# A change to a kernel

A Trainium2 kernel in raw Bass. Each change is traced through the code before it is run; then its result is given, and at the end why.

## The inputs

From the reference program:

~~~python
kernel_name = 'mk_gnn_resnorm_d1_gnn_r8_697fc6'
~~~

The reference program's inputs, by name, type and shape:

~~~text
x: float32 [6250, 256]
src: int32 [100000]
dst: int32 [100000]
L0_gnn_Wq: float32 [256, 256]
L0_gnn_bq: float32 [256]
L0_gnn_Wk: float32 [256, 256]
L0_gnn_bk: float32 [256]
L0_gnn_Wv: float32 [256, 256]
L0_gnn_bv: float32 [256]
L0_gnn_Wp: float32 [256, 256]
L0_gnn_bp: float32 [256]
L0_gnn_ln_g: float32 [256]
L0_gnn_ln_b: float32 [256]
L0_gnn_W1: float32 [1024, 256]
L0_gnn_b1: float32 [1024]
L0_gnn_W2: float32 [256, 1024]
L0_gnn_b2: float32 [256]
~~~

## The kernel

This version passes the check below. Parts that the changes do not touch are left out, as marked.

~~~python
import concourse.bass as bass
from concourse import mybir
from contextlib import ExitStack
P = 128
C, H = 256, 8
HD = C // H
HIDDEN = 4 * C
KC = C // P
FC = HIDDEN // P
ACC = C + H
TILES = 4
SLOTS = 8
HALF_TURN = SLOTS // 2
HALF = 16
WIN = 32
WINDOW_STARTS = (0, 10, 25, 41)
PAIR_TILES = 2 * TILES
# ... lines 18 to 26 left out
SB = 2 * P
X_SLOTS = 5
ST_SLOTS = 4
# ... lines 30 to 47 stand in the diff
    Q_UNITS = EARLY_Q + TURNS - 1
    Q_CHECKED = (PAIRS - 2) // 4
    ROWS = UNITS * SB
    KV_HALVES = sum(kv_halves(u) for u in range(UNITS))
    SUPERBLOCKS = -(-nodes // SB)
    FIRST_ROWS = nodes - (SUPERBLOCKS - 1) * SB
    WINDOWS = -(-nodes // P)
    CHECKED = PAIRS // 4
# ... lines 56 to 63 stand in the diff
    kv_dram = nc.dram_tensor("kv_rows", [KV_HALVES * P, 2 * C], f32).ap()
    q_dram = nc.dram_tensor("q_rows", [Q_UNITS * SB, C], f32).ap()
    agg_dram = nc.dram_tensor("agg_rows", [ROWS, ACC], f32).ap()
    ctx, early = ExitStack(), ExitStack()
    with ctx:
        def sb(name, shape, dt=f32, stack=ctx):
            return stack.enter_context(nc.sbuf_tensor(name, shape, dt))
        def sem(name):
            return ctx.enter_context(nc.semaphore(name))
        iota_row = sb("iota_row", [P, P])
        iota_col = sb("iota_col", [P, 1])
# ... lines 75 to 109 stand in the diff
        onehotT = sb("onehotT", [P, 4, 2 * P])
# ... lines 111 to 117 stand in the diff
        acc_sb = sb("acc_sb", [P, 4, ACC])
        agg_in = sb("agg_in", [P, 2, ACC])
# ... lines 120 to 127 left out
        hT = sb("hT", [P, KC, SB])
# ... lines 129 to 133 left out
        root = sb("root", [P, 4, 6])
        window_base = sb("window_base", [P, 1])
# ... lines 136 to 142 stand in the diff
        xT_parts = sb("xT_parts", [P, 2, 2, KC, SB], f32r, early)
        kv_out = sb("kv_out", [P, ST_SLOTS, 2, 2 * C], f32, early)
# ... lines 145 to 150 stand in the diff
        bank6 = ctx.enter_context(nc.psum_tensor("bank6", [P, 512], f32))
        bank7 = ctx.enter_context(nc.psum_tensor("bank7", [P, 512], f32))
        s_const = sem("constants_ready")
        s_ident = sem("ident_cleared")
        s_placer = sem("place_rows_ready")
# ... lines 156 to 162 stand in the diff
        s_w2 = sem("ffn2_weights_in")
        s_whi = sem("qkv_weights_hi")
        s_wlo = sem("qkv_weights_lo")
        s_bias = sem("bias_parts")
        s_lo = sem("bias_lo_row_in")
# ... lines 168 to 171 left out
        s_mm = sem("kv_projected")
# ... lines 173 to 185 left out
        s_tstart = sem("tile_starts_ready")
        s_start = sem("window_starts_ready")
# ... lines 188 to 193 stand in the diff
        s_qe = sem("q_rows_ready")
        s_prod = sem("prod_ready")
# ... lines 196 to 198 left out
        s_ev = sem("weighted_ready")
# ... lines 200 to 223 left out
        f_ev = sem("ffn1_biased")
# ... lines 225 to 254 left out
        s_gate_sp = sem("gate_sp")
        block = ctx.enter_context(nc.Block())
        def weight_part(t):
            return (slice(t, t + 1), slice(C, 3 * C)) if t < KC else (slice(0, KC), slice(0, C))
# ... lines 259 to 273 stand in the diff
                return TILES
            return sum((n // 2 * PAIR_TILES + 2 * t + n % 2) * P < EDGES for t in range(TILES))
        def pairs_needed(s):
            return min(4 * s + 3, PAIRS) if isinstance(s, int) else 4 * s + 3
        def general_tiles(eng, window_start=None, group_start=None, tile=None, window_end=None):
            with eng.Fori(0, WINDOWS) as w:
# ... lines 280 to 292 left out
        def on_general(eng, path):
            eng.wait_ge(s_flag, 1)
# ... lines 295 to 297 left out
        def gather_rows(rows, index):
            return nc.gpsimd.indirect_dma_start(
                out=rows, out_offset=None, in_=kv_dram,
                in_offset=bass.IndirectOffsetOnAxis(ap=index, axis=0))
# ... lines 302 to 309 left out
        def wv_transposes(bank=bank6):
            for a in range(2):
                for k in range(KC):
                    last = nc.tensor.transpose(bank[:, (a * KC + k) * P:(a * KC + k + 1) * P],
# ... lines 314 to 317 left out
        def bias_matmul(rows, col):
            cols = slice(col, col + rows.shape[1])
            nc.tensor.matmul(rows, one_rows[:], bias_rows[:, cols], start=True, stop=False)
        def out_projection():
            bias_matmul(bank6[:], 0)
            for a in range(2):
                for k in range(KC):
                    last = nc.tensor.matmul(bank6[:, a * C:(a + 1) * C],
# ... lines 326 to 332 left out
        def h_transposes():
            for k in range(KC):
                for a in range(2):
                    last = nc.tensor.transpose(bank7[:, k * SB + a * P:k * SB + (a + 1) * P],
                                               hn[:, a, k * P:(k + 1) * P], ident[:])
            return last
        def scale_hT():
            for k in range(KC):
                last = nc.scalar.activation(hT[:, k], bank7[:, k * SB:(k + 1) * SB], ACT.Identity,
                                            scale=lngb_sb[:, k, 0:1], bias=lngb_sb[:, k, 1:2])
            return last
        def ffn1_pair(pair, bank=bank7):
            for j in range(2):
                f = 2 * pair + j
                for k in range(KC):
                    last = nc.tensor.matmul(bank[:, j * SB:(j + 1) * SB],
# ... lines 349 to 351 left out
        def bias_pair(pair, bank=bank7):
            for j in range(2):
                f = 2 * pair + j
                last = nc.scalar.activation(hid[:, f], bank[:, j * SB:(j + 1) * SB], ACT.Identity,
# ... lines 356 to 359 left out
        def ffn2_part(fs, bank=bank6):
            if fs[0] == 0:
                bias_matmul(bank[:], 2 * C)
            for f in fs:
                for a in range(2):
                    last = nc.tensor.matmul(bank[:, a * C:(a + 1) * C], hid[:, f, a * P:(a + 1) * P],
# ... lines 366 to 370 left out
        def moments(tiles, step):
            rows = [(i, x2[:, i] if i < 2 else z[:, i - 2]) for i in range(tiles.start, tiles.stop)]
            step(*[nc.vector.bn_stats(stats[:, i], v) for i, v in rows])
            nc.vector.sem_inc(s_gate_dve, 1)
# ... lines 375 to 386 left out
        def scale_rows(to, rows, first, tiles=range(2)):
            for a in tiles:
                last = nc.scalar.activation(to[:, a], rows[:, a], ACT.Identity, scale=root[:, first + a, 0:1],
                                            bias=root[:, first + a, 5:6])
            return last
        def norm_rows(to, rows, first):
            for a in range(2):
                last = nc.vector.tensor_scalar(to[:, a], rows[:, a], mv[:, first + a, 0:1],
# ... lines 395 to 411 left out
        def _(sp):
# ... lines 413 to 421 left out
            def load_destination_rows(turn, t):
                cols = bass.ds(turn * (SLOTS * P) + t * (HALF_TURN * P), HALF_TURN * P)
                sp.dma_start(dst_rows[:, t], edge_dstT[:, cols]).then_inc(s_drow[t], 16)
# ... lines 425 to 427 left out
            load_weight(KC)
            sp.dma_start(bkv_sb[:], b_kv.broadcast_to([P, 2 * C])).then_inc(s_bq, 16)
            sp.dma_start(bq_sb[:], b_q.broadcast_to([P, C])).then_inc(s_bq, 16)
            for u in range(1, min(X_SLOTS, UNITS)):
# ... lines 432 to 437 stand in the diff
                load_destination_rows(0, t)
            for u in range(UNITS):
# ... lines 440 to 443 left out
                if u < EARLY_Q:
                    sp.wait_ge(s_qb, u + 1)
                    sp.dma_start(q_dram[u * SB:(u + 1) * SB, :].rearrange("(a p) n -> p a n", p=P), q_out[:, u])\
# ... lines 447 to 455 stand in the diff
            sp.wait_ge(s_qst, 16 * EARLY_Q)
            def pair_base(p):
                sp.sem_inc(s_gate_sp, 1)
                return sp.value_load(bases_sb[0:1, bass.ds(p, 1)], min_val=0, max_val=NODES - 1)
            def load_q_windows(p, slot):
# ... lines 461 to 463 left out
                for i in range(TILES):
                    sp.dma_start(qwin[WIN * i:WIN * (i + 1), slot], q_dram[bass.ds(base + WINDOW_STARTS[i], WIN), :])\
                        .then_inc(s_qwin[slot], 16)
            def load_next_rows(turn, t):
                sp.wait_ge(s_ohT, 4 * turn + 2 * t + 2)
                sp.sem_inc(s_gate_sp, 1)
# ... lines 470 to 477 stand in the diff
            def load_q_unit(turn):
                if exists(turn - 1, Q_UNITS - EARLY_Q):
                    sp.wait_ge(f_qm, turn)
                    sp.sem_inc(s_gate_sp, 1)
                sp.dma_start(xq_sb[:], xT[:, bass.ds((turn + EARLY_Q) * SB, SB)].rearrange("(k p) n -> p k n", p=P))\
                    .then_inc(f_xq, 16)
            def store_q_unit(turn):
                sp.wait_ge(f_qb, turn + 1)
                sp.sem_inc(s_gate_sp, 1)
                sp.dma_start(q_dram[bass.ds((turn + EARLY_Q) * SB, SB), :].rearrange("(a p) n -> p a n", p=P), q_next[:])\
                    .then_inc(f_qst, 16)
            def store_sums(p, slot):
                base = pair_base(p)
                sp.wait_ge(s_accc, p + 1)
                if exists(p - 1, PAIRS):
                    sp.sem_inc(s_gate_sp, 1)
                    sp.wait_ge(s_aggst, 16 * p)
                sp.sem_inc(s_gate_sp, 1)
# ... lines 496 to 504 stand in the diff
                if (turn, i) in ((0, 7), (1, 1)):
                    k = turn
                    sp.dma_start(w1_sb[:, k * HIDDEN:(k + 1) * HIDDEN], w1T[k * P:(k + 1) * P, :]).then_inc(s_w1, 16)
                if (turn, i) in ((1, 3), (1, 5)):
                    fs = slice((i // 4) * FC // 2 * P, (i // 4 + 1) * FC // 2 * P)
                    sp.dma_start(w2_sb[:, (i // 4) * FC // 2 * C:(i // 4 + 1) * FC // 2 * C]
                                 .rearrange("p (k n) -> p k n", k=FC // 2),
                                 w2T[fs, :].rearrange("(k p) n -> p k n", p=P)).then_inc(s_w2, 16)
            def load_node_sums(s):
                sp.wait_ge(s_aggst, 16 * pairs_needed(s))
                if exists(s - 1, SUPERBLOCKS):
                    sp.sem_inc(s_gate_sp, 1)
                    sp.wait_ge(f_wv, s)
                sp.sem_inc(s_gate_sp, 1)
                load_sums(s).then_inc(f_agg, 16)
            def load_node_x(s):
                if exists(s - 1, SUPERBLOCKS):
                    sp.wait_ge(f_xx, s)
                sp.sem_inc(s_gate_sp, 1)
                load_x(s).then_inc(f_x, 16)
            def load_last_x(s):
                sp.wait_ge(f_x, 16 * s)
                sp.wait_ge(f_qst, 16 * (Q_UNITS - EARLY_Q))
                sp.sem_inc(s_gate_sp, 1)
                load_x(s, q_next).then_inc(f_x, 16)
            def store_nodes(s):
                sp.wait_ge(f_out, s + 1)
                if exists(s - 1, SUPERBLOCKS):
                    sp.sem_inc(s_gate_sp, 1)
                    sp.wait_ge(f_st, 16 * s)
                sp.sem_inc(s_gate_sp, 1)
# ... lines 536 to 571 left out
            last = SUPERBLOCKS - 1
# ... lines 573 to 575 left out
            for a in range(2):
                sp.wait_ge(f_out, SUPERBLOCKS + a)
                first = (last - 1) * SB + FIRST_ROWS + a * P
                sp.dma_start(out[first:first + P, :], y_out[:, a]).then_inc(f_st, 16)
            sp.wait_ge(f_st, 16 * (SUPERBLOCKS + 1))
            def general():
                sp.sem_inc(g_turn, 1)
                def window(w):
                    sp.wait_ge(g_turn, w * (HALVES * HALF) + 1)
                    sp.sem_inc(s_gate_sp, 1)
                    sp.dma_start(qwin[:, 0], q_dram[bass.ds(w * P, P), :]).then_inc(g_q, 16)
                def group(n, g):
                    sp.wait_ge(g_turn, n * HALF + 1)
                    sp.sem_inc(s_gate_sp, 1)
                    sp.dma_start(src_sb[:, 0], edge_src[:, bass.ds(g * HALF, HALF)]).then_inc(g_src, 16)
                    sp.dma_start(g_dst_sb[:], edge_dst[:, bass.ds(g * HALF, HALF)]).then_inc(g_dst, 16)
                def store(w):
                    sp.wait_ge(g_turn, (w + 1) * (HALVES * HALF) + 1)
                    sp.sem_inc(s_gate_sp, 1)
                    sp.dma_start(agg_dram[bass.ds(w * P, P), :], acc_sb[:, 0]).then_inc(g_st, 16)
                    sp.wait_ge(g_st, 16 * (w + 1))
                    sp.sem_inc(s_gate_sp, 1)
                general_tiles(sp, window_start=window, group_start=group, window_end=store)
                def nodes(s):
                    if exists(s - 1, SUPERBLOCKS):
                        sp.wait_ge(g_out, 16 * s)
                        sp.sem_inc(s_gate_sp, 1)
# ... lines 603 to 605 left out
                    sp.sem_inc(s_gate_sp, 1)
# ... lines 607 to 611 left out
        def _(pool):
            nc.gpsimd.memset(ident[:], 0.0).then_inc(s_ident, 1)
# ... lines 614 to 625 left out
            for i in range(TILES):
# ... lines 627 to 630 left out
            nc.gpsimd.memset(one_rows[:].bitcast(f32), 1.0).then_inc(s_const, 1)
            pool.wait_ge(s_ident, 1)
# ... lines 633 to 638 stand in the diff
            def edges(turn, r, parity):
                for i in range(SLOTS):
                    n = SLOTS * turn + i
# ... lines 642 to 644 left out
                    if i % 4 == 0:
                        pool.wait_ge(s_src[buffer], 16 * (r + 1))
# ... lines 647 to 653 stand in the diff
            def general():
                def group(n, g):
                    pool.wait_ge(g_src, 16 * (n + 1))
                def tile(m, n, i):
                    pool.wait_ge(g_turn, m + 1)
                    pool.sem_inc(s_gate_pool, 1)
                    gather_rows(kv[:, 0, 0, :], src_sb[:, 0, i:i + 1]).then_inc(g_kv[i], 16)
# ... lines 661 to 663 left out
        def _(pe):
            def split_matmul(rows, terms):
                passes = [(l[i], r[j]) for i, j in ((0, 0), (0, 1), (1, 0)) for l, r in terms]
                for n, (lhsT, rhs) in enumerate(passes):
                    last = nc.tensor.matmul(rows, lhsT, rhs, start=(n == 0), stop=(n == len(passes) - 1))
                return last
            def first_rows(rows):
# ... lines 671 to 680 left out
                for k in range(KC):
                    last = nc.tensor.matmul(rows, x_lo[k], w_hi[k], start=False, stop=(k == KC - 1))
                return last
            for u in range(UNITS):
                if u:
                    pe.wait_ge(s_xlo, u + 1)
                for a in range(kv_halves(u)):
# ... lines 688 to 690 left out
                    if n == 0:
                        first_rows(quad[:, 0, :]).then_inc(s_mm, 1)
# ... lines 693 to 696 left out
                    ) for k in range(KC)]).then_inc(s_mm, 1)
# ... lines 698 to 701 left out
                if u == 0:
                    pe.wait_ge(s_whi, KC + 1)
                    pe.wait_ge(s_wlo, KC + 1)
                for a in range(2):
                    rows = (bank4, bank5)[u % 2][:, a * C:(a + 1) * C]
                    last = split_matmul(rows, [(
# ... lines 708 to 710 left out
                last.then_inc(s_qm, 1)
# ... lines 712 to 716 left out
            def q_rows(n, slot, p, uses):
                pe.wait_ge(s_qwin[slot // 2], 64 * uses)
                pe.wait_ge(s_ohT, p + 1)
# ... lines 720 to 722 left out
                for i in range(TILES):
                    rows = slice(WIN * i, WIN * (i + 1))
                    last = nc.tensor.matmul(quad[:, i, 0:C], onehotT[rows, slot // 2, cols], qwin[rows, slot // 2],
                                            start=True, stop=True)
                last.then_inc(s_qe, 1)
            def sums(n, slot, p):
                pe.wait_ge(s_ev, n + 1)
                if slot % 2 == 0 and exists(p - 1, PAIRS):
                    pe.wait_ge(s_accc, p)
                for i in range(TILES):
                    last = nc.tensor.matmul(bank4[WIN * i:WIN * (i + 1), 0:ACC],
                                            onehot[:, slot // 2, TILES * (slot % 2) + i, :], ev[:, slot % 4, i],
                                            start=(slot % 2 == 0 and (i > 0 or not exists(p - 1, PAIRS))),
                                            stop=(slot % 2 == 1), skip_group_check=(i == 0))
                last.then_inc(s_part, 1)
            def project_q(turn):
                pe.wait_ge(f_xq, 16 * (turn + 1))
                if exists(turn - 3, SUPERBLOCKS):
                    pe.wait_ge(f_z, turn - 2)
# ... lines 742 to 749 stand in the diff
                    pe.wait_ge(f_qb, s + 2)
                if exists(s - 2, SUPERBLOCKS):
                    pe.wait_ge(f_z, s - 1)
                wv_transposes().then_inc(f_wvT, 1)
            def project_out(s):
# ... lines 755 to 762 stand in the diff
                if exists(s - 1, SUPERBLOCKS):
                    pe.wait_ge(f_ev, 4 * s)
                h_transposes().then_inc(f_hTp, 1)
            def ffn1(s, pair):
                pe.wait_ge(f_hT, s + 1)
                if pair == 0 and isinstance(s, int) and s == 0:
                    pe.wait_ge(s_w1, 32)
                if pair > 0:
                    pe.wait_ge(f_ev, 4 * s + pair)
                ffn1_pair(pair).then_inc(f_f1, 1)
            def ffn2(s, part):
                if part == 0 and isinstance(s, int) and s == 0:
# ... lines 775 to 781 left out
                last = ffn2_part(F2_PARTS[part])
                if part == 2:
                    last.then_inc(f_f2, 1)
            def edges(turn, r, parity):
                for i in range(SLOTS):
# ... lines 787 to 793 left out
                    if exists(n - 2, BATCHES):
                        sums(n - 2, (i - 2) % SLOTS, 4 * turn + (i - 2) // 2)
# ... lines 796 to 800 left out
            def node_steps(turn, i):
# ... lines 802 to 807 stand in the diff
                    transpose_wv(turn - 1)
# ... lines 809 to 816 left out
            pe.wait_ge(s_kvb, KV_HALVES)
            pe.wait_ge(s_qb, EARLY_Q)
            pe.wait_ge(s_chk, 8)
# ... lines 820 to 826 stand in the diff
            pe.wait_ge(f_gelu, s - 1)
# ... lines 828 to 848 left out
            pe.wait_ge(s_ev, BATCHES)
# ... lines 850 to 859 left out
            def general():
                def tile(m, n, i):
                    pe.wait_ge(g_oh, m + 1)
                    nc.tensor.transpose(bank4[:, 0:P], g_onehot[:], ident[:]).then_inc(g_ohT, 1)
# ... lines 864 to 869 left out
                def window(w):
                    pe.wait_ge(g_q, 16 * (w + 1))
                    pe.sem_inc(s_gate_pe, 1)
# ... lines 873 to 890 left out
        def _(act):
            def x_high(u):
                act.wait_ge(s_x[u % X_SLOTS], 16 * (u // X_SLOTS + 1))
                if u >= 2:
                    act.wait_ge(s_mm, 2 * u - 2)
                    act.wait_ge(s_qm, min(u - 1, EARLY_Q))
                nc.scalar.activation(xT_parts[:, u % 2, 0], xT_sb[:, u % X_SLOTS], ACT.Copy).then_inc(s_xhi, 1)
            def weight_high(t):
                ks, cols = weight_part(t)
                act.wait_ge(s_w[t], 16)
                nc.scalar.activation(wqkv_sb[:, 0, ks, cols], wqkv_in[:, ks, cols], ACT.Copy).then_inc(s_whi, 1)
            weight_high(0)
            x_high(0)
            for t in range(1, KC + 1):
# ... lines 905 to 910 stand in the diff
                    act.wait_ge(s_ohT, p)
                nc.scalar.activation(distance[:], dst_rows[:, slot // 2, slot % 2 * 2 * P:(slot % 2 + 1) * 2 * P],
                                     ACT.Abs, bias=minus_start[:, bass.ds(p, 1)]).then_inc(s_dist, 1)
# ... lines 914 to 916 left out
                nc.scalar.activation(onehotT[:, slot], distance[:], ACT.Relu, scale=-1.0, bias=one_col[:])                    .then_inc(s_ohT, 1)
            def exponent(n, slot):
                act.wait_ge(s_clip, n + 1)
                if exists(n - 1, BATCHES):
                    act.wait_ge(s_ev, n)
                if exists(n - 4, BATCHES):
                    act.wait_ge(s_part, n - 3)
                first = EX_COL + slot % 2 * TILES * H
# ... lines 925 to 928 left out
            def stage(p, slot):
# ... lines 930 to 932 left out
                nc.scalar.activation(staged[:, slot % 2], bank4[:, 0:ACC], ACT.Copy).then_inc(s_stc, 1)
            def copy_sums(p, slot):
                act.wait_ge(s_mrg, p + 1)
                if exists(p - 4, PAIRS):
                    act.wait_ge(s_aggst, 16 * (p - 3))
# ... lines 938 to 946 stand in the diff
                    act.wait_ge(f_hTp, c)
# ... lines 948 to 963 left out
            def ffn1_bias(s, pair):
# ... lines 965 to 967 left out
                bias_pair(pair).then_inc(f_ev, 1)
            def gelu(s, fs=range(FC)):
                act.wait_ge(f_ev, 4 * s + 4)
# ... lines 971 to 973 left out
            def last_gelus(s):
                act.wait_ge(f_f2, s)
                for f in range(FC):
                    act.wait_ge(f_f1, 4 * s + f // 2 + 1)
                    nc.scalar.activation(hid[:, f], quad[:, (2, 3, 0, 1)[f // 2], f % 2 * SB:(f % 2 + 1) * SB],
# ... lines 979 to 986 stand in the diff
                    copy_wv(turn - 1)
# ... lines 988 to 1014 left out
            act.wait_ge(s_kvb, KV_HALVES)
            act.wait_ge(s_qb, EARLY_Q)
            act.wait_ge(s_const, 9)
            nc.scalar.activation(bank5[:, IOTA_COL:IOTA_COL + WIN], iota_row[:, 0:WIN], ACT.Copy).then_inc(s_iota, 1)
            act.wait_ge(s_start, 1)
            act.wait_ge(s_rise, 2)
# ... lines 1021 to 1026 stand in the diff
            act.wait_ge(f_y, s)
            copy_wvT(bank4).then_inc(f_wvTc, 1)
# ... lines 1029 to 1039 left out
            def general():
                def tile(m, n, i):
                    act.wait_ge(g_ohT, m + 1)
                    nc.scalar.activation(onehotT[:, 0, 0:P], bank4[:, 0:P], ACT.Copy).then_inc(g_ohTc, 1)
# ... lines 1044 to 1062 left out
        def _(dve):
            def x_low(u):
                dve.wait_ge(s_xhi, u + 1)
                nc.vector.tensor_tensor(xT_parts[:, u % 2, 1], xT_sb[:, u % X_SLOTS],
                                        xT_parts[:, u % 2, 0].bitcast(f32), ALU.subtract).then_inc(s_xlo, 1)
            def add_biases(u):
                for a in range(kv_halves(u)):
                    n = 2 * u + a
                    dve.wait_ge(s_mm, n + 1)
# ... lines 1072 to 1105 left out
            def check_step(k):
# ... lines 1107 to 1111 left out
                if k == 1:
# ... lines 1113 to 1117 left out
                    nc.vector.tensor_tensor(by_pair(dloc[:]), by_pair(dloc[:]),
                                            tile_start[:].rearrange("p h i -> p (h i)").unsqueeze(1)
                                            .broadcast_to([P, PAIRS, PAIR_TILES]), ALU.subtract).then_inc(s_dloc, 1)
                if k == 2:
                    nc.vector.tensor_scalar(minus_start[:], bases_sb[:, 0:PAIRS], place_row[:], -1.0,
                                            ALU.add, ALU.mult).then_inc(s_start, 1)
                    nc.vector.tensor_tensor(base_rise[:], bases_sb[:, 1:PAIRS + 1], bases_sb[:, 0:PAIRS],
                                            ALU.subtract).then_inc(s_rise, 1)
# ... lines 1126 to 1133 left out
                if k == 5:
                    nc.vector.tensor_tensor(by_pair(beyond[:]), over_tiles(bases_sb[:, 1:PAIRS + 1]),
                                            by_pair(dst_sb[:]), ALU.subtract)
                    nc.vector.memset(parts[:, 2], -float(NO_NODE)).then_inc(s_chk, 1)
# ... lines 1138 to 1161 left out
            def set_flag():
# ... lines 1163 to 1168 left out
                nc.vector.tensor_tensor(slack[:, PAIRS + CHECKED:PAIRS + CHECKED + Q_CHECKED], q_ends[:],
                                        bases_sb[0:1, 5:PAIRS:4], ALU.subtract).then_inc(s_chk, 1)
# ... lines 1171 to 1177 left out
            def weight_low(t):
                ks, cols = weight_part(t)
                dve.wait_ge(s_whi, t + 1)
                nc.vector.tensor_tensor(wqkv_sb[:, 1, ks, cols], wqkv_in[:, ks, cols],
                                        wqkv_sb[:, 0, ks, cols].bitcast(f32), ALU.subtract).then_inc(s_wlo, 1)
            weight_low(0)
            x_low(0)
            for t in range(1, KC + 1):
                weight_low(t)
            x_low(1)
            dve.wait_ge(s_bq, 32)
            for u in range(UNITS):
# ... lines 1190 to 1195 stand in the diff
            def onehots(p, slot):
                if exists(p - 1, PAIRS):
# ... lines 1198 to 1200 left out
                nc.vector.tensor_tensor(onehot[:, slot],
                                        dloc[:, bass.ds(p * PAIR_TILES, PAIR_TILES)].unsqueeze(2)
                                        .broadcast_to([P, PAIR_TILES, WIN]),
                                        bank5[:, IOTA_COL:IOTA_COL + WIN].unsqueeze(1)
# ... lines 1205 to 1211 stand in the diff
                nc.vector.tensor_tensor(prod[:, slot % 2].rearrange("p (i c) -> p i c", c=C), kv[:, slot, :, 0:C],
                                        quad[:, :, 0:C], ALU.mult).then_inc(s_prod, 1)
            def scores(n, slot):
# ... lines 1215 to 1217 left out
                nc.vector.tensor_reduce(score[:, slot % 2], prod[:, slot % 2].rearrange("p (h d) -> p h d", d=HD),
# ... lines 1219 to 1225 left out
            def weight(n, slot):
                dve.wait_ge(s_exp, n + 1)
                first = EX_COL + slot % 2 * TILES * H
                nc.vector.tensor_tensor(ev[:, slot % 4, :, 0:C].rearrange("p i (h d) -> p i h d", d=HD),
# ... lines 1230 to 1232 left out
                                        ALU.mult).then_inc(s_ev, 1)
# ... lines 1234 to 1264 left out
            def output(s, bank=bank6):
                dve.wait_ge(f_f2, s + 1)
                dve.wait_ge(f_xx, s + 1)
# ... lines 1268 to 1277 stand in the diff
                def step(*instructions):
# ... lines 1279 to 1294 left out
            def node_steps(turn, i):
                if i == 1 and exists(turn - 2, SUPERBLOCKS):
                    residual_twice(turn - 2)
                if i == 2 and exists(turn, Q_UNITS - EARLY_Q):
# ... lines 1299 to 1306 stand in the diff
                if i == 6 and exists(turn - 1, SUPERBLOCKS):
                    norm_roots(turn - 1)
            def edges(turn, r, parity):
                for i in range(SLOTS):
                    n = SLOTS * turn + i
                    if exists(n - 1, BATCHES):
                        clip(n - 1, (i - 1) % SLOTS)
# ... lines 1314 to 1347 left out
            def general():
                dve.wait_ge(g_turn, 1)
                nc.vector.memset(window_base[:], -float(P)).then_inc(g_win, 1)
                def window(w):
# ... lines 1352 to 1359 left out
                    dve.sem_inc(s_gate_dve, 1)
                def group(n, g):
                    dve.wait_ge(g_dst, 16 * (n + 1))
                    nc.vector.tensor_tensor(g_dloc[:], g_dst_sb[:], window_base[:].broadcast_to([P, HALF]),
                                            ALU.subtract).then_inc(g_loc, 1)
                    dve.wait_ge(g_loc, n + 1)
                def tile(m, n, i):
# ... lines 1367 to 1387 left out
                    dve.sem_inc(s_gate_dve, 1)
                def stored(w):
                    dve.wait_ge(g_st, 16 * (w + 1))
                    dve.sem_inc(s_gate_dve, 1)
                general_tiles(dve, window_start=window, group_start=group, tile=tile, window_end=stored)
                def nodes(s):
# ... lines 1394 to 1415 left out
                    dve.sem_inc(s_gate_dve, 1)
                general_nodes(dve, nodes)
            on_general(dve, general)
def kernel(**inputs):
# ... lines 1420 to 1426 left out
    src = np.concatenate([a["src"], np.zeros(fill, a["src"].dtype)])
    dst = np.concatenate([a["dst"], np.full(fill, NO_NODE, a["dst"].dtype)])
    order = np.arange(EDGE_COLS).reshape(PAIRS, TILES, 2).transpose(0, 2, 1).reshape(-1)
    tiles_dst = dst.reshape(EDGE_COLS, P)[order]
    rows_dst = np.full((TURNS * SLOTS, TILES, P), NO_NODE, dst.dtype)
    rows_dst[:BATCHES] = tiles_dst.reshape(BATCHES, TILES, P)
    firsts = np.minimum(np.arange(PAIRS) * PAIR_TILES * P, EDGES - 1)
    bases = np.concatenate([np.zeros(1, dst.dtype), dst[firsts[1:]], np.full(1, NODES - 1, dst.dtype)])
# ... lines 1435 to 1445 stand in the diff
        "edge_src": np.concatenate([src.reshape(EDGE_COLS, P)[order].T, np.zeros((P, 4 * HALF), src.dtype)], axis=1),
        "edge_dst": tiles_dst.T,
        "edge_dstT": np.repeat(rows_dst.transpose(1, 0, 2).reshape(TILES, -1), WIN, axis=0),
# ... lines 1449 to 1452 left out
    arrays = {k: np.ascontiguousarray(v) for k, v in arrays.items()}
# ... lines 1454 to 1459 left out
~~~

## The check

Each version is built for the chip and then run in the instruction-level simulator with its race detector on. The run must end, and the outputs must be finite and agree with the reference within bounds. A version can fail by a data race, a semaphore race, a deadlock, NaN or inf, wrong values, a read of memory that it has not written, or a refusal by the build. The simulator fills memory that was never written with NaN and refuses most reads of bytes that still belong to an earlier tile. The race detector takes semaphore waits and drains, with what follows from them, as order. Queue order serves between TensorE's matmuls and transposes, except in the row-tile case below; on another engine it does not order a compute instruction's write after an earlier compute instruction's read, whatever the distance. It also counts as data races, when nothing orders them, two engines on one PSUM bank and 32-partition quadrant, reads included; two matmuls from different row tiles of one tiling mode into one bank and quadrant; and two Pool instructions in which different Q7 cores both read or both write the same 16 partitions, the cores being counted from each operand's start partition. A wait on an engine's compute instruction covers its earlier compute instructions. Most reads of SBUF or PSUM bytes last written under another tensor's name are refused, padding included.

## Change 1, to the kernel above

~~~diff
--- before.py
+++ after.py
@@ -30,18 +30,24 @@
 EARLY_Q = 2
 CHECK_FROM = 3
 CHECK_STEPS = 13
+BIAS_SPLIT = (14, 16, 18)
+X_TILE = TILES - 1
+X_COPIED = {5: 3, 7: 6}
 EX_COL = 0
 IOTA_COL = 2 * TILES * H
 GENERAL_STEPS = 15 + FC + 2 * NORM_STEPS
 def configure(nodes, edges):
     global NODES, EDGES, BATCHES, PAIRS, TURNS, HALVES, EDGE_COLS, FULL_TILES, REST
     global UNITS, ROWS, SUPERBLOCKS, FIRST_ROWS, WINDOWS, CHECKED, Q_UNITS, Q_CHECKED, LAST_TILES
-    global KV_HALVES
+    global KV_HALVES, LOOPED, LOOP_FROM, X_TILES
     NODES, EDGES = nodes, edges
     HALVES = -(-edges // (P * HALF))
     BATCHES = HALVES * HALF // TILES
     PAIRS = BATCHES // 2
     TURNS = -(-(BATCHES + 3) // SLOTS)
+    LOOPED = max(TURNS - 7, 0) // 2
+    LOOP_FROM = 6 if LOOPED else TURNS - 1
+    X_TILES = [(turn, i) for turn in range(TURNS) for i in x_slots(turn)]
     EDGE_COLS = BATCHES * TILES
     FULL_TILES, REST = divmod(edges, P)
     UNITS = max(-(-(nodes + STORE_ROWS) // SB), EARLY_Q)
@@ -56,8 +62,19 @@
     LAST_TILES = FULL_TILES - (PAIRS - 1) * PAIR_TILES
 def kv_halves(u):
     return 1 if u * SB + P >= NODES else 2
+def x_slots(turn):
+    if not isinstance(turn, int) or LOOP_FROM <= turn < LOOP_FROM + 2 * LOOPED:
+        return (7,)
+    return (5, 7) if turn < 2 else ()
+def x_index(turn, i):
+    return X_TILES.index((turn, i)) if isinstance(turn, int) else turn + (X_TILES.index((LOOP_FROM, i)) - LOOP_FROM)
+def kv_done(turn, i):
+    if isinstance(turn, int):
+        return sum(16 * (TILES - (i in x_slots(u))) for u in range(turn + 1))
+    each = 16 * (TILES - (i in x_slots(turn)))
+    return turn * each + (kv_done(LOOP_FROM, i) - LOOP_FROM * each)
 configure(6250, 100000)
-def gnn_program(nc, xT, x, w_qkvT, b_kv, b_q, wpT, b_rows, ln_gb, w1T, b1, w2T, edge_src, edge_dst, edge_dstT,
+def gnn_program(nc, xT, x, x_src, w_qkvT, b_kv, b_q, wpT, b_rows, ln_gb, w1T, b1, w2T, edge_src, edge_dst, edge_dstT,
                 bases, out):
     f32, f32r, i32 = mybir.dt.float32, mybir.dt.float32r, mybir.dt.int32
     ALU, ACT, AX = mybir.AluOpType, mybir.ActivationFunctionType, mybir.AxisListType
@@ -75,35 +92,31 @@
         ident = sb("ident", [P, P])
         one_rows = sb("one_rows", [2, P], f32r)
         one_col = sb("one_col", [P, 1])
-        tile_start = sb("tile_start", [P, 2, TILES])
         place_row = sb("place_row", [P, 1])
         place = sb("place", [P, 2, P])
         minus_start = sb("minus_start", [P, PAIRS])
         node_ends = sb("node_ends", [1, CHECKED])
         q_ends = sb("q_ends", [1, Q_CHECKED])
-        wq_sb = sb("wq_sb", [P, KC * C])
+        wqkv_in = sb("wqkv_in", [P, KC, 3 * C])
         bq_sb = sb("bq_sb", [P, C])
         xq_sb = sb("xq_sb", [P, KC, SB])
         q_next = sb("q_next", [P, 2, C])
         wp_sb = sb("wp_sb", [P, KC * C])
         w1_sb = sb("w1_sb", [P, KC * HIDDEN])
         w2_sb = sb("w2_sb", [P, FC * C])
-        bias_in = sb("bias_in", [1, 4 * C])
-        bias_rows = sb("bias_rows", [2, 4 * C], f32r)
-        bias_lo = sb("bias_lo", [1, 4 * C], f32r)
+        bias_rows = sb("bias_rows", [2, 6 * C], f32r)
         lngb_sb = sb("lngb_sb", [P, KC, 2])
         b1_sb = sb("b1_sb", [P, FC])
         general_flag = sb("general_flag", [1, 1], i32)
         bases_sb = sb("bases_sb", [P, PAIRS + 1], i32)
-        dst_sb = sb("dst_sb", [P, EDGE_COLS], i32)
         dloc = sb("dloc", [P, EDGE_COLS])
-        beyond = sb("beyond", [P, EDGE_COLS])
         base_rise = sb("base_rise", [P, PAIRS])
         carry_all = sb("carry_all", [P, PAIRS])
-        parts = sb("parts", [P, 3, PAIR_TILES + 1])
         margins = sb("margins", [P, 6])
         least = sb("least", [1, 4])
         slack = sb("slack", [1, PAIRS + CHECKED + Q_CHECKED])
+        xg = sb("xg", [P, len(X_TILES), C])
+        xgT = sb("xgT", [P, KC, P])
         src_sb = sb("src_sb", [P, 4, HALF], i32)
         dst_rows = sb("dst_rows", [P, 2, HALF_TURN * P], i32)
         distance = sb("distance", [P, 2 * P])
@@ -111,7 +124,6 @@
         onehot = sb("onehot", [P, 4, PAIR_TILES, WIN])
         staged = sb("staged", [P, 2, ACC])
         qwin = sb("qwin", [P, 4, C])
-        prod = sb("prod", [P, 2, TILES * C])
         score = sb("score", [P, 2, TILES * H])
         clipped = sb("clipped", [P, 2, TILES * H])
         ev = sb("ev", [P, 4, TILES, ACC])
@@ -136,7 +148,13 @@
         g_dst_sb = sb("g_dst_sb", [P, HALF], i32)
         g_dloc = sb("g_dloc", [P, HALF])
         g_onehot = sb("g_onehot", [P, P])
-        wqkv_in = sb("wqkv_in", [P, KC, 3 * C], f32, early)
+        bias_in = sb("bias_in", [1, 6 * C], f32, early)
+        bias_lo = sb("bias_lo", [1, 6 * C], f32r, early)
+        dst_sb = sb("dst_sb", [P, EDGE_COLS], i32, early)
+        beyond = sb("beyond", [P, EDGE_COLS], f32, early)
+        parts = sb("parts", [P, 3, PAIR_TILES + 1], f32, early)
+        tile_start = sb("tile_start", [P, 2, TILES], f32, early)
+        x_src_sb = sb("x_src_sb", [P, len(X_TILES)], i32, early)
         wqkv_sb = sb("wqkv_sb", [P, 2, KC, 3 * C], f32r, early)
         bkv_sb = sb("bkv_sb", [P, 2 * C], f32, early)
         xT_sb = sb("xT_sb", [P, X_SLOTS, KC, SB], f32, early)
@@ -145,6 +163,7 @@
         q_out = sb("q_out", [P, EARLY_Q, 2, C], f32, early)
         early.close()
         kv = sb("kv", [P, SLOTS, TILES, 2 * C])
+        prod = sb("prod", [P, 2, TILES * C])
         quad = ctx.enter_context(nc.psum_tensor("quad", [P, 4, 512], f32))
         bank4 = ctx.enter_context(nc.psum_tensor("bank4", [P, 512], f32))
         bank5 = ctx.enter_context(nc.psum_tensor("bank5", [P, 512], f32))
@@ -156,7 +175,6 @@
         s_place = sem("places_ready")
         s_w = [sem(f"qkv_weights_in{t}") for t in range(KC + 1)]
         s_bq = sem("qkv_biases_in")
-        s_wq = sem("q_weights_in")
         s_rows = sem("node_rows_in")
         s_wp = sem("out_weights_in")
         s_w1 = sem("ffn1_weights_in")
@@ -188,6 +206,13 @@
         s_dist = sem("distances_ready")
         s_qwin = [sem(f"q_window_in{t}") for t in range(4)]
         s_kv = [sem(f"kv_in{t}") for t in range(SLOTS)]
+        s_xsrc = sem("x_sources_in")
+        s_xg = sem("x_rows_in")
+        s_xrow = sem("x_tile_copied")
+        s_xkv = sem("x_kv_ready")
+        s_xgT = sem("x_rows_transposed")
+        s_xgTc = sem("x_columns_copied")
+        s_xkvm = sem("x_rows_projected")
         s_oh = sem("onehots_ready")
         s_ohT = sem("transposed_onehots_ready")
         s_stc = sem("sums_staged")
@@ -259,15 +284,13 @@
         def exists(n, count):
             return 0 <= n < count if isinstance(n, int) else True
         def turns(eng, body):
-            looped = max(TURNS - 7, 0) // 2
-            first = 6 if looped else TURNS - 1
-            for turn in range(first):
+            for turn in range(LOOP_FROM):
                 body(turn, turn // 2, turn % 2)
-            if looped:
-                with eng.Fori(3, 3 + looped) as r:
+            if LOOPED:
+                with eng.Fori(LOOP_FROM // 2, LOOP_FROM // 2 + LOOPED) as r:
                     body(2 * r, r, 0)
                     body(2 * r + 1, r, 1)
-            for turn in range(first + 2 * looped, TURNS):
+            for turn in range(LOOP_FROM + 2 * LOOPED, TURNS):
                 body(turn, turn // 2, turn % 2)
         def gathered(n):
             if not isinstance(n, int) or n < SLOTS:
@@ -432,6 +455,7 @@
                 load_unit(u)
             sp.dma_start(dst_sb[:], edge_dst).then_inc(s_dst, 16)
             sp.dma_start(bases_sb[:], bases.broadcast_to([P, PAIRS + 1])).then_inc(s_dst, 16)
+            sp.dma_start(x_src_sb[:], x_src).then_inc(s_xsrc, 16)
             for h in range(min(4, HALVES)):
                 sp.dma_start(src_sb[:, h], edge_src[:, h * HALF:(h + 1) * HALF]).then_inc(s_src[h], 16)
             for t in range(2):
@@ -447,9 +471,10 @@
                         .then_inc(s_qst, 16)
                 if u + X_SLOTS < UNITS:
                     load_unit(u + X_SLOTS)
+                if u == min(BIAS_SPLIT[2], UNITS - 1):
+                    sp.wait_ge(s_bias, 2)
+                    sp.dma_start(bias_rows[1:2].bitcast(f32), bias_lo[:].bitcast(f32)).then_inc(s_lo, 16)
                 if u == EARLY_Q - 1:
-                    sp.dma_start(wq_sb[:].rearrange("p (k n) -> p k n", k=KC),
-                                 w_qkvT[:, 0:C].rearrange("(k p) n -> p k n", p=P)).then_inc(s_wq, 16)
                     sp.dma_start(bias_in[:], b_rows).then_inc(s_rows, 16)
                     sp.dma_start(lngb_sb[:], ln_gb).then_inc(s_rows, 16)
                     sp.dma_start(b1_sb[:], b1).then_inc(s_rows, 16)
@@ -470,8 +495,8 @@
                 load_destination_rows(turn + 1, t)
             def load_sources(turn, parity, t):
                 for b in range(4):
-                    sp.wait_ge(s_kv[4 * t + b], 64 * (turn + 1))
-                sp.sem_inc(s_gate_sp, 1)
+                    sp.wait_ge(s_kv[4 * t + b], kv_done(turn, 4 * t + b))
+                    sp.sem_inc(s_gate_sp, 1)
                 buffer = 2 * parity + t
                 sp.dma_start(src_sb[:, buffer], edge_src[:, bass.ds((2 * turn + (4 + t)) * HALF, HALF)])\
                     .then_inc(s_src[buffer], 16)
@@ -496,9 +521,6 @@
                 sp.dma_start(agg_dram[bass.ds(base, STORE_ROWS), :], acc_sb[FIRST_OUT:FIRST_OUT + STORE_ROWS, slot])\
                     .then_inc(s_aggst, 16)
             def load_weights(turn, i):
-                if (turn, i) == (0, 6):
-                    sp.wait_ge(s_bias, 2)
-                    sp.dma_start(bias_rows[1:2].bitcast(f32), bias_lo[:].bitcast(f32)).then_inc(s_lo, 16)
                 if (turn, i) == (0, 5):
                     sp.dma_start(wp_sb[:].rearrange("p (k n) -> p k n", k=KC),
                                  wpT.rearrange("(k p) n -> p k n", p=P)).then_inc(s_wp, 16)
@@ -633,6 +655,14 @@
             pool.wait_ge(s_placer, TILES)
             nc.gpsimd.affine_select(out=ident[:], in_=ident[:], compare_op=ALU.not_equal, fill=1.0,
                                     base=0, pattern=[[-1, P]], channel_multiplier=1).then_inc(s_const, 1)
+            pool.wait_ge(s_xsrc, 16)
+            for k in range(len(X_TILES)):
+                pool.wait_ge(s_mm, min(4 + 2 * k, KV_HALVES))
+                nc.gpsimd.indirect_dma_start(
+                    out=xg[:, k, :], out_offset=None, in_=x,
+                    in_offset=bass.IndirectOffsetOnAxis(ap=x_src_sb[:, k:k + 1], axis=0)).then_inc(s_xg, 16)
+            pool.wait_ge(s_lo, 16)
+            pool.wait_ge(s_xg, 16 * len(X_TILES))
             for t in range(min(ST_SLOTS, UNITS)):
                 pool.wait_ge(s_kvst[t], 16 * (-(-(UNITS - t) // ST_SLOTS)))
             pool.wait_ge(s_qst, 16 * EARLY_Q)
@@ -647,7 +677,7 @@
                     if exists(n - SLOTS, BATCHES):
                         pool.wait_ge(s_ev, n - SLOTS + 1)
                     pool.sem_inc(s_gate_pool, 1)
-                    for t in range(gathered(n)):
+                    for t in range(X_TILE if i in x_slots(turn) else gathered(n)):
                         col = (i % 4) * TILES + t
                         gather_rows(kv[:, i, t, :], src_sb[:, buffer, col:col + 1]).then_inc(s_kv[i], 16)
             turns(pool, edges)
@@ -742,8 +772,22 @@
                 for a in range(2):
                     for k in range(KC):
                         last = nc.tensor.matmul(bank6[:, a * C:(a + 1) * C], xq_sb[:, k, a * P:(a + 1) * P],
-                                                wq_sb[:, k * C:(k + 1) * C], start=(k == 0), stop=(k == KC - 1))
+                                                wqkv_in[:, k, 0:C], start=(k == 0), stop=(k == KC - 1))
                 last.then_inc(f_qm, 1)
+            def transpose_x(turn, i):
+                if exists(turn - 2, SUPERBLOCKS):
+                    pe.wait_ge(f_ev, 4 * (turn - 1))
+                k = x_index(turn, i)
+                pe.wait_ge(s_xrow, k + 1)
+                for j in range(KC):
+                    last = nc.tensor.transpose(bank7[:, j * P:(j + 1) * P], distance[:, j * P:(j + 1) * P], ident[:])
+                last.then_inc(s_xgT, 1)
+            def project_x(turn, i):
+                pe.wait_ge(s_xgTc, x_index(turn, i) + 1)
+                bias_matmul(bank7[:], 4 * C)
+                for j in range(KC):
+                    last = nc.tensor.matmul(bank7[:], xgT[:, j], wqkv_in[:, j, C:3 * C], start=False, stop=(j == KC - 1))
+                last.then_inc(s_xkvm, 1)
             def transpose_wv(s):
                 pe.wait_ge(f_wv, s + 1)
                 if exists(s + 1, Q_UNITS - EARLY_Q):
@@ -755,8 +799,6 @@
                 pe.wait_ge(f_wvTc, s + 1)
                 if isinstance(s, int) and s == 0:
                     pe.wait_ge(s_wp, 16)
-                    pe.wait_ge(s_bias, 2)
-                    pe.wait_ge(s_lo, 16)
                 out_projection().then_inc(f_y, 1)
             def transpose_h(s):
                 pe.wait_ge(f_hn, s + 1)
@@ -802,6 +844,10 @@
                 ends = isinstance(turn, int) and turn == TURNS - 1
                 if i <= 3 and exists(turn - 2, SUPERBLOCKS):
                     ffn1(turn - 2, i)
+                if i + 3 in x_slots(turn):
+                    transpose_x(turn, i + 3)
+                if i + 2 in x_slots(turn):
+                    project_x(turn, i + 2)
                 if i == 1 and exists(turn, Q_UNITS - EARLY_Q):
                     project_q(turn)
                 if i == 3 and exists(turn - 1, SUPERBLOCKS):
@@ -820,7 +866,8 @@
             nc.tensor.transpose(bank6[0:1, 0:P], margins[:, 4:5], ident[:]).then_inc(s_chkT, 1)
             pe.wait_ge(s_iota, 1)
             q_rows(0, 0, 0, 1)
-            pe.wait_ge(s_wq, 16)
+            pe.wait_ge(s_bias, 2)
+            pe.wait_ge(s_lo, 16)
             pe.wait_ge(s_chk, 11)
             turns(pe, edges)
             s = SUPERBLOCKS - 1
@@ -905,6 +952,9 @@
                 weight_high(t)
             for u in range(1, UNITS):
                 x_high(u)
+                if u == min(BIAS_SPLIT[0], UNITS - 1):
+                    act.wait_ge(s_rows, 16 * 3)
+                    nc.scalar.activation(bias_rows[0:1], bias_in[:], ACT.Copy).then_inc(s_bias, 1)
             def transposed_onehots(p, slot, uses):
                 act.wait_ge(s_drow[slot // 2], 16 * uses)
                 if exists(p - 1, PAIRS):
@@ -938,9 +988,22 @@
                 nc.scalar.activation(acc_sb[:, slot], bank4[:, 0:ACC], ACT.Copy).then_inc(s_accc, 1)
             def select_carry(p, slot):
                 nc.scalar.activation(place[:, slot % 2, 0:1], carry_all[:, bass.ds(p, 1)], ACT.Copy).then_inc(s_csel, 1)
-            def split_biases():
-                act.wait_ge(s_rows, 16 * 3)
-                nc.scalar.activation(bias_rows[0:1], bias_in[:], ACT.Copy).then_inc(s_bias, 1)
+            def copy_x_rows(turn, i):
+                act.wait_ge(s_ohT, 4 * turn + (i - 5) // 2 + 3)
+                nc.scalar.activation(distance[:], xg[:, bass.ds(x_index(turn, i), 1), :].rearrange("p k n -> p (k n)"),
+                                     ACT.Copy).then_inc(s_xrow, 1)
+            def copy_x_columns(turn, i):
+                k = x_index(turn, i)
+                act.wait_ge(s_xgT, k + 1)
+                if exists(k - 1, len(X_TILES)):
+                    act.wait_ge(s_xkvm, k)
+                nc.scalar.activation(xgT[:].rearrange("p k n -> p (k n)"), bank7[:, 0:KC * P], ACT.Copy)\
+                    .then_inc(s_xgTc, 1)
+            def copy_x_kv(turn, i):
+                act.wait_ge(s_xkvm, x_index(turn, i) + 1)
+                if exists(turn - 1, TURNS):
+                    act.wait_ge(s_ev, SLOTS * (turn - 1) + i + 1)
+                nc.scalar.activation(kv[:, i, X_TILE, :], bank7[:], ACT.Copy).then_inc(s_xkv, 1)
             def norm_h(c):
                 act.wait_ge(f_ln, NORM_STEPS * (c + 1))
                 if exists(c - 1, SUPERBLOCKS):
@@ -979,8 +1042,13 @@
                                          ACT.Gelu, bias=b1_sb[:, f:f + 1]).then_inc(f_tail, 1)
             def node_steps(turn, i):
                 ends = isinstance(turn, int) and turn == TURNS - 1
-                if i == 4 and isinstance(turn, int) and turn == 0:
-                    split_biases()
+                for j in x_slots(turn):
+                    if i == X_COPIED[j]:
+                        copy_x_kv(turn, j)
+                if i + 4 in x_slots(turn):
+                    copy_x_rows(turn, i + 4)
+                if i + 3 in x_slots(turn):
+                    copy_x_columns(turn, i + 3)
                 if i <= 3 and exists(turn - 2, SUPERBLOCKS):
                     ffn1_bias(turn - 2, i)
                 if i == 3 and exists(turn - 1, SUPERBLOCKS):
@@ -1021,6 +1089,7 @@
             act.wait_ge(s_place, 2)
             for p in range(2):
                 transposed_onehots(p, p, 1)
+            act.wait_ge(s_xg, 16 * len(X_TILES))
             turns(act, edges)
             s = SUPERBLOCKS - 1
             act.wait_ge(f_wvT, s + 1)
@@ -1190,6 +1259,10 @@
                 add_biases(u)
                 if u + 2 < UNITS:
                     x_low(u + 2)
+                if u == min(BIAS_SPLIT[1], UNITS - 1):
+                    dve.wait_ge(s_bias, 1)
+                    nc.vector.tensor_tensor(bias_lo[:], bias_in[:], bias_rows[0:1].bitcast(f32), ALU.subtract)\
+                        .then_inc(s_bias, 1)
                 for k in range(CHECK_STEPS):
                     if u == min(CHECK_FROM + k, UNITS - 1):
                         check_step(k)
@@ -1205,7 +1278,9 @@
                                         .broadcast_to([P, PAIR_TILES, WIN]),
                                         ALU.is_equal).then_inc(s_oh, 1)
             def products(n, slot, turn):
-                dve.wait_ge(s_kv[slot], 64 * turn + 16 * gathered(n))
+                dve.wait_ge(s_kv[slot], kv_done(turn, slot) - 16 * (TILES - gathered(n)))
+                if slot in x_slots(turn):
+                    dve.wait_ge(s_xkv, x_index(turn, slot) + 1)
                 dve.wait_ge(s_qe, n + 1)
                 if exists(n - 2, BATCHES):
                     dve.wait_ge(s_score, n - 1)
@@ -1268,10 +1343,6 @@
                 if exists(s - 1, SUPERBLOCKS):
                     dve.wait_ge(f_out, s)
                 output_sum(bank).then_inc(f_z, 1)
-            def split_biases():
-                dve.wait_ge(s_bias, 1)
-                nc.vector.tensor_tensor(bias_lo[:], bias_in[:], bias_rows[0:1].bitcast(f32), ALU.subtract)\
-                    .then_inc(s_bias, 1)
             def norm_tiles(c):
                 return slice(0 if exists(c, SUPERBLOCKS) else 2, 4 if exists(c - 2, SUPERBLOCKS) else 2)
             def norm_step(c, steps):
@@ -1299,8 +1370,6 @@
                     q_bias(turn)
                 if i == 3 and exists(turn - 1, SUPERBLOCKS):
                     normalise(turn - 1)
-                if i == 5 and isinstance(turn, int) and turn == 0:
-                    split_biases()
                 if i == 5 and exists(turn - 1, SUPERBLOCKS):
                     residual(turn - 1)
                     norm_moments(turn - 1)
@@ -1435,11 +1504,12 @@
     arrays = {
         "xT": np.concatenate([x.T, np.zeros((C, (Q_UNITS + 1) * SB - NODES), x.dtype)], axis=1),
         "x": x,
+        "x_src": src.reshape(EDGE_COLS, P)[order][[(SLOTS * turn + i) * TILES + X_TILE for turn, i in X_TILES]].T,
         "w_qkvT": np.concatenate([a[p + "Wq"], a[p + "Wk"], a[p + "Wv"]], axis=0).T,
         "b_kv": np.concatenate([a[p + "bk"], a[p + "bv"]])[None],
         "b_q": a[p + "bq"][None],
         "wpT": a[p + "Wp"].T,
-        "b_rows": np.concatenate([a[p + "bp"], a[p + "bp"], a[p + "b2"], a[p + "b2"]])[None],
+        "b_rows": np.concatenate([a[p + "bp"], a[p + "bp"], a[p + "b2"], a[p + "b2"], a[p + "bk"], a[p + "bv"]])[None],
         "ln_gb": np.stack([a[p + "ln_g"], a[p + "ln_b"]], axis=1).reshape(KC, P, 2).transpose(1, 0, 2),
         "w1T": a[p + "W1"].T, "b1": a[p + "b1"].reshape(FC, P).T,
         "w2T": a[p + "W2"].T,
~~~

### Trace

1. Inventory, in diff order.
   - Constants: `BIAS_SPLIT`, `X_TILE`, `X_COPIED`, `X_TILES`, `LOOPED`, `LOOP_FROM`, plus `x_slots`, `x_index`, `kv_done`.
   - Permanent SBUF: `wq_sb` goes. `wqkv_in` stays for the whole run, `bias_rows` grows to 6C, and `xg` and `xgT` are new.
   - Early SBUF: `bias_in`, `bias_lo`, `dst_sb`, `beyond`, `parts`, `tile_start`, `x_src_sb`. `prod` now follows `kv` in the reused space.
   - Semaphores: `s_wq` goes, seven `s_x*` come.
   - SP: `x_src` load, moved `bias_lo` copy, `load_sources` counts.
   - Pool: gathers into `xg`, two new waits, three gathers in an x slot.
   - PE: `transpose_x` and `project_x` on bank7, moved bias waits.
   - ACT: `copy_x_rows`, `copy_x_columns`, `copy_x_kv`. DVE: moved bias split, `products` waits.
   - Host: `x_src`, longer `b_rows`.

2. Numbers. HALVES = 49, BATCHES = 196, PAIRS = 98, TURNS = 25, LOOPED = 9, LOOP_FROM = 6, so the loop covers turns 6 to 23. Turns 0 and 1 give slots 5 and 7, turns 6 to 23 slot 7, which makes 4 + 18 = 22 tiles. `x_index` at (6,7) is 4, and in the loop `turn - 2`; turn 23 gives 21, the last row of `xg`.

3. Does `kv_done` match what Pool issues? Slot 7: turns 0 and 1 give 48 each, turns 2 to 5 give 64 each, turn 6 gives 48, total 400. The symbolic form at turn 6 is 6·48 + (400 − 288) = 400. Slot 5 at turn 6: 96 + 320 = 416, again equal. Pool's `range(X_TILE if i in x_slots(turn) else gathered(n))` issues just these. At turn 24 only batches 194 and 195 gather three tiles; `- 16 * (TILES - gathered(n))` subtracts one. Every wait asks for a full total, as the Trainium skill (DMA: Bandwidth & Descriptors) requires.

4. Host index: column `(SLOTS*turn+i)*TILES+X_TILE` after `[order]` is the column that Pool would have used for t = 3. The shape is [128, 22]. The key order in `arrays` matches the new parameter.

5. Early overlays. Could a gather into `kv` destroy `dst_sb`, `beyond`, `parts` or `tile_start` while DVE still checks? Check steps run at u = 3 to 15, before `add_biases(16)`. Pool waits for all of `s_kvst`. The line that ties a store to `s_kvb` is left out, but the store reads `kv_out`, which DVE fills after the checks. `bias_lo` is held by `pool.wait_ge(s_lo, 16)`, which also covers `bias_in`, since SP waits `s_bias` 2 first. `x_src_sb` is held by `pool.wait_ge(s_xg, 16 * len(X_TILES))`.

6. ACT also writes `kv`, and in turn 0 `copy_x_kv` has no `s_ev` wait. Which bytes? The early stack puts `xT_parts` near 43.4 to 51.6 KB and `kv_out` near 51.6 to 68.0 KB. Slot 5 tile 3 is 47104 to 49152, in `xT_parts`, whose PE readers end before `act.wait_ge(s_kvb, KV_HALVES)`. Slot 7 tile 3 is 63488 to 65536, in `kv_out`, which store DMAs read. At i = 6 ACT has run exponents of earlier batches; `act.wait_ge(s_clip, n + 1)` rests on `products`, on `s_kv`, on Pool, on `s_kvst`. The exact call lines are left out, but six slots of pipeline stand before it. `prod` is written only after `s_kv`, so it follows `s_kvst` and `s_qst`.

7. Bias move. ACT splits at u = 14, after SP loads the rows at u = 1. DVE subtracts after `add_biases(16)`, SP copies at u = 18. `x_high(14)` needs only `s_mm` 26, so no cycle arises. PE now waits `s_bias` 2 and `s_lo` before `turns`, ahead of every `bias_matmul`; cols 1024 to 1536 fit 6C.

8. Removed `s_wq`: `project_q` reads `wqkv_in[:, k, 0:C]`. PE waited `s_wlo` KC+1 at u = 0, behind ACT's `s_w[t]`. The bytes keep that one name throughout.

9. `distance` is shared with `transposed_onehots`. `copy_x_rows` for slot 5 at i = 1 waits `s_ohT` 4·turn+3; slot 7 at i = 3 waits 4·turn+4, so the last Relu read is over. Could the next one-hot overwrite it before PE reads? ACT waits `s_xgT` in `copy_x_columns` at i = 2 and 4. One-hots at odd i, before `node_steps`, would fit: two before the loop plus one each at i = 1 and 3 give 4·turn+4. The call lines are left out; were they later, ACT would wait for itself, which stays a residual risk.

10. bank7, slot 5 then 7 in turn 0: transpose i = 2, copy out i = 2, project i = 3, copy to `kv` i = 3, transpose again i = 4. Does the second transpose race the ACT read? It waits `s_xrow`, and in ACT `node_steps` at i = 3 `copy_x_kv` comes before `copy_x_rows`. The Trainium skill (PSUM) forbids two engines on one bank and quadrant at once; this order prevents it. `project_x` waits `s_xgTc`, and `xgT` reuse waits `s_xkvm`.

11. bank7 against the node work, turn 12: `ffn1(10, 3)` sits at i = 3, and `transpose_x` at i = 4 waits `f_ev` 4·11 = 44, reached by `ffn1_bias(10, 3)`. `norm_roots` comes at DVE i = 6, so `norm_h` follows; `copy_x_kv` is first in ACT's step 6, so `f_hn`, which `transpose_h` waits on, covers it. For turns 0 and 1 no earlier ffn1 exists.

12. Deadlock at a middle trip: ACT i = 3 rows, PE i = 4 transpose, ACT i = 4 columns, PE i = 5 project, ACT i = 6 copy, then `products` waits `s_xkv`. `copy_x_kv` asks `s_ev` 8·turn, about six slots old. Each dependency goes forward.

13. Reuse of kv tile 3: ACT after a gather is behind `s_ev` of the same slot; the gather after ACT waits `s_ev, n - SLOTS + 1`, whose products waited `s_xkv`.

14. Operands: the group is 512 fp32, one bank. ACT may read PSUM, Pool never touches it, and the f32r bias start with fp32 followers is as in `out_projection`.

15. Space: permanent goes −24844 + 31744; the later phase is `kv` 65536 + `prod` 8192 = 73728, against about 72 KB early. That is near 15 KB more than before. Lines declaring several tensors are left out, so the total cannot be formed; the visible part leaves it close to the limit.

16. Forecast: no fault follows from the printed lines. The riskiest access is ACT's turn-0 write of slot 7 over `kv_out`, closed by `act.wait_ge(s_clip, n + 1)` back to `s_kvst`. Remaining risks are SBUF space and the unseen call positions. A pass is expected.

Verdict before the run: it passes the check (chance of passing: 75 in 100).

### Result

The version passed the check.

## Why change 1 passed

A near version failed with a data race:

~~~text
RaceCondition: Single-core race (core 0)
WRITE(kv) without proper synchronization with prior op READ(x_src_sb) that updates x_rows_in to 16, but this WRITE only waited on x_rows_in >= 0. The current op is SDMA packets on SWDGE queue 0 (qPoolDynamic) engines 0,1,2,3,4,5,6,7,8,9,10,11,12,13,14,15 (#31 on engine 0).
Prior Instruction I-2842 :  PL DMACopy out=[dt.float32@xg_set:[[5632, 128], [1, 256]]] in=[dt.float32@x_set:[[256, 6250], [1, 256]], dt.int32@x_src_sb_set:[[22, 128], [1, 1]], R[Pool_last_index_2840]] queue=qPoolDynamic mode=Copy oob_is_err=True cce_op=AluOpType.bypass single_packet=False ant_dge_precooked=False  update:S[x_rows_in]+=16
[cut]
~~~

From that version to this one (the hunks that bear on the fault; 7 others are left out):

~~~diff
--- before.py
+++ after.py
@@ -661,4 +663,5 @@
                     in_offset=bass.IndirectOffsetOnAxis(ap=x_src_sb[:, k:k + 1], axis=0)).then_inc(s_xg, 16)
             pool.wait_ge(s_lo, 16)
+            pool.wait_ge(s_xg, 16 * len(X_TILES))
             for t in range(min(ST_SLOTS, UNITS)):
                 pool.wait_ge(s_kvst[t], 16 * (-(-(UNITS - t) // ST_SLOTS)))
~~~

The likeliest place to break was reuse of the early space. `x_src_sb` is declared in `early`, and `kv` takes the same bytes after `early.close()`. Packed in declaration order, `x_src_sb` lies at about bytes 18700 to 18800 of that region, inside slot 2, tile 1 of `kv` (18432 to 20480).

Pool's index-driven gathers into `xg` read `x_src_sb`, and Pool then issues the gathers into `kv`. `pool.wait_ge(s_xg, 16 * len(X_TILES))` requires 352, the full count of all 22 gathers, before any `kv` gather is issued.

The near version lacks that line. Its message names exactly this pair: prior I-2842, a DMACopy into `xg` reading `x_src_sb`, which takes `x_rows_in` to 16, against a WRITE(kv) that "only waited on x_rows_in >= 0". Which `kv` tile it was is not printed; slot 2, tile 1 is likely. Pool's other waits there (`s_lo`, `s_kvst`, `s_qst`) count other transfers. ACT's wait on `s_xg` does not hold Pool.

The deciding rule is in the Trainium skill (DMA: Bandwidth & Descriptors), and the message agrees for this pair: sharing a queue is no substitute for the wait between an indirect DMA that reads its indices and a later gather that writes over them; the completion semaphore's full count orders them.

On a chip. No chip run of this version is shown, and a pass in the simulator leaves that open.

The trace in hindsight. The forecast was right. Step 5 decided it, quoting the `s_xg` wait as what holds `x_src_sb`; step 16 ranked another access as riskier.

False: step 7, "needs only `s_mm` 26". `x_high(14)` also waits `s_x[4]` at 48 and `s_qm` at 2; no cycle follows from these. Step 1's "two new waits" on Pool is also false: the diff adds four wait lines there, on `s_xsrc`, `s_mm`, `s_lo` and `s_xg`.

Step 9 (one-hot call positions), step 11 (where `norm_h` and `transpose_h` are called) and step 6 (the chain to `s_kvst`) rested on left-out lines; the pass settles them for the simulator. Step 15's "close to the limit" was a guess without the missing declarations; the build accepted the space. Its sums, −24844 and +31744, recount correctly.

To carry over. When an index tensor of an indirect DMA moves into space that a later tensor reuses, check that every write over the indices' bytes, from whichever engine, is ordered after the full completion of every gather that reads the indices.
